# First pass: one buffer per hidden quarter for the gated product, with its reuse wait rewritten, and part of the vector engine's trip order rearranged

A Trainium2 kernel in raw Bass, reviewed for correctness before it was run.

## The reference

~~~python
import numpy as np
import jax
import jax.numpy as jnp
def _softmax(x, axis=-1):
    return jax.nn.softmax(x, axis=axis)
def _gelu(x):
    return jax.nn.gelu(x, approximate=True)
def _silu(x):
    return jax.nn.silu(x)
def _sigmoid(x):
    return jax.nn.sigmoid(x)
def _layernorm(x, axis=-1, eps=1e-05):
    m = jnp.mean(x, axis=axis, keepdims=True)
    v = jnp.var(x, axis=axis, keepdims=True)
    return (x - m) / jnp.sqrt(v + eps)
def _scatter_add(tgt, idx, src, axis=0):
    return tgt.at[idx].add(src)
def _segment_sum(src, seg, n):
    return jax.ops.segment_sum(src, seg, n)
kernel_name = 'mk_sandwich_d1_jaxref_r4_2f2326'
def setup_inputs(seed: int=0):
    np.random.seed(seed)
    _w = jnp.asarray
    def _L0_attn_setup():
        import jax, jax.numpy as jnp
        import numpy as np
        from jax import lax
        SHIFT = 1
        GAMMA = 0.25
        def q_shift_1d(x, shift=SHIFT, gamma=GAMMA):
            B, T, C = x.shape
            c1 = int(C * gamma)
            c2 = int(C * gamma * 2)
            fwd = jnp.pad(x[:, :T - shift, :c1], ((0, 0), (shift, 0), (0, 0)))
            bwd = jnp.pad(x[:, shift:, c1:c2], ((0, 0), (0, shift), (0, 0)))
            return jnp.concatenate([fwd, bwd, x[:, :, c2:]], axis=-1)
        def wkv_scan(w, u, k, v):
            B, T, C = k.shape
            ew = jnp.exp(w)
            def step(carry, kv):
                a, b = carry
                kt, vt = kv
                eku = jnp.exp(u + kt)
                out = (a + eku * vt) / (b + eku)
                ek = jnp.exp(kt)
                return ((a * ew + ek * vt, b * ew + ek), out)
            k_t = jnp.moveaxis(k, 1, 0)
            v_t = jnp.moveaxis(v, 1, 0)
            init = (jnp.zeros((B, C), k.dtype), jnp.zeros((B, C), k.dtype))
            _, ys = lax.scan(step, init, (k_t, v_t))
            return jnp.moveaxis(ys, 0, 1)
        key = jax.random.key(seed)
        ks = jax.random.split(key, 10)
        B, T, C = (8, 1024, 256)
        s = 1.0 / np.sqrt(C)
        return {'x': jax.random.normal(ks[0], (B, T, C), jnp.float32), 'Wk': jax.random.normal(ks[1], (C, C), jnp.float32) * s, 'Wv': jax.random.normal(ks[2], (C, C), jnp.float32) * s, 'Wr': jax.random.normal(ks[3], (C, C), jnp.float32) * s, 'Wo': jax.random.normal(ks[4], (C, C), jnp.float32) * s, 'spatial_decay': jax.random.normal(ks[5], (C,), jnp.float32), 'spatial_first': jax.random.normal(ks[6], (C,), jnp.float32), 'mix_k': jax.random.uniform(ks[7], (C,), jnp.float32), 'mix_v': jax.random.uniform(ks[8], (C,), jnp.float32), 'mix_r': jax.random.uniform(ks[9], (C,), jnp.float32)}
    _L0_attn_in = _L0_attn_setup()
    def _L0_ffn_setup():
        import jax, jax.numpy as jnp
        import numpy as np
        DIM = 256
        INTER = 256
        E = 8
        TOPK = 2
        ROUTE_SCALE = 1.0
        SHARED_INTER = 512
        B, S = (4, 512)
        def _moe_forward(x, gate_w, gate_b, w1, b1, w3, b3, w2, b2, ws1, bs1, ws3, bs3, ws2, bs2):
            Bq, Sq, D = x.shape
            xt = x.reshape(-1, D)
            logits = (xt @ gate_w.T + gate_b).astype(jnp.float32)
            scores = jax.nn.softmax(logits, axis=-1)
            top_w, top_i = jax.lax.top_k(scores, TOPK)
            weights = (top_w * ROUTE_SCALE).astype(x.dtype)
            gate_dense = jnp.sum(jax.nn.one_hot(top_i, E, dtype=x.dtype) * weights[..., None], axis=1)
            def expert(w1e, b1e, w3e, b3e, w2e, b2e):
                h = jax.nn.silu(xt @ w1e.T + b1e) * (xt @ w3e.T + b3e)
                return h @ w2e.T + b2e
            outs = jax.vmap(expert)(w1, b1, w3, b3, w2, b2)
            y = jnp.einsum('etd,te->td', outs, gate_dense)
            z = jax.nn.silu(xt @ ws1.T + bs1) * (xt @ ws3.T + bs3) @ ws2.T + bs2
            return (y + z).reshape(Bq, Sq, D)
        key = jax.random.key(seed)
        ks = jax.random.split(key, 10)
        def w(k, shape, scale=0.02):
            return jax.random.normal(k, shape, jnp.float32) * scale
        return {'x': jax.random.normal(ks[0], (B, S, DIM), jnp.float32), 'gate_w': w(ks[1], (E, DIM)), 'gate_b': jnp.zeros((E,), jnp.float32), 'w1': w(ks[2], (E, INTER, DIM)), 'b1': jnp.zeros((E, INTER), jnp.float32), 'w3': w(ks[3], (E, INTER, DIM)), 'b3': jnp.zeros((E, INTER), jnp.float32), 'w2': w(ks[4], (E, DIM, INTER)), 'b2': jnp.zeros((E, DIM), jnp.float32), 'ws1': w(ks[5], (SHARED_INTER, DIM)), 'bs1': jnp.zeros((SHARED_INTER,), jnp.float32), 'ws3': w(ks[6], (SHARED_INTER, DIM)), 'bs3': jnp.zeros((SHARED_INTER,), jnp.float32), 'ws2': w(ks[7], (DIM, SHARED_INTER)), 'bs2': jnp.zeros((DIM,), jnp.float32)}
    _L0_ffn_in = _L0_ffn_setup()
    _d = {'L0_attn_x': _L0_attn_in['x'], 'L0_attn_Wk': _L0_attn_in['Wk'], 'L0_attn_Wv': _L0_attn_in['Wv'], 'L0_attn_Wr': _L0_attn_in['Wr'], 'L0_attn_Wo': _L0_attn_in['Wo'], 'L0_attn_spatial_decay': _L0_attn_in['spatial_decay'], 'L0_attn_spatial_first': _L0_attn_in['spatial_first'], 'L0_attn_mix_k': _L0_attn_in['mix_k'], 'L0_attn_mix_v': _L0_attn_in['mix_v'], 'L0_attn_mix_r': _L0_attn_in['mix_r'], 'L0_ffn_gate_w': _L0_ffn_in['gate_w'], 'L0_ffn_gate_b': _L0_ffn_in['gate_b'], 'L0_ffn_w1': _L0_ffn_in['w1'], 'L0_ffn_b1': _L0_ffn_in['b1'], 'L0_ffn_w3': _L0_ffn_in['w3'], 'L0_ffn_b3': _L0_ffn_in['b3'], 'L0_ffn_w2': _L0_ffn_in['w2'], 'L0_ffn_b2': _L0_ffn_in['b2'], 'L0_ffn_ws1': _L0_ffn_in['ws1'], 'L0_ffn_bs1': _L0_ffn_in['bs1'], 'L0_ffn_ws3': _L0_ffn_in['ws3'], 'L0_ffn_bs3': _L0_ffn_in['bs3'], 'L0_ffn_ws2': _L0_ffn_in['ws2'], 'L0_ffn_bs2': _L0_ffn_in['bs2']}
    _x0 = _d['L0_attn_x']
    _d['L0_attn_x'] = jax.random.normal(jax.random.fold_in(jax.random.key(seed), 1), (16, 512, 256), dtype=_x0.dtype)
    del _x0
    return _d
def reference(L0_attn_x, L0_attn_Wk, L0_attn_Wv, L0_attn_Wr, L0_attn_Wo, L0_attn_spatial_decay, L0_attn_spatial_first, L0_attn_mix_k, L0_attn_mix_v, L0_attn_mix_r, L0_ffn_gate_w, L0_ffn_gate_b, L0_ffn_w1, L0_ffn_b1, L0_ffn_w3, L0_ffn_b3, L0_ffn_w2, L0_ffn_b2, L0_ffn_ws1, L0_ffn_bs1, L0_ffn_ws3, L0_ffn_bs3, L0_ffn_ws2, L0_ffn_bs2):
    def _L0_attn_ref(x, Wk, Wv, Wr, Wo, spatial_decay, spatial_first, mix_k, mix_v, mix_r):
        import jax, jax.numpy as jnp
        import numpy as np
        from jax import lax
        SHIFT = 1
        GAMMA = 0.25
        def q_shift_1d(x, shift=SHIFT, gamma=GAMMA):
            B, T, C = x.shape
            c1 = int(C * gamma)
            c2 = int(C * gamma * 2)
            fwd = jnp.pad(x[:, :T - shift, :c1], ((0, 0), (shift, 0), (0, 0)))
            bwd = jnp.pad(x[:, shift:, c1:c2], ((0, 0), (0, shift), (0, 0)))
            return jnp.concatenate([fwd, bwd, x[:, :, c2:]], axis=-1)
        def wkv_scan(w, u, k, v):
            B, T, C = k.shape
            ew = jnp.exp(w)
            def step(carry, kv):
                a, b = carry
                kt, vt = kv
                eku = jnp.exp(u + kt)
                out = (a + eku * vt) / (b + eku)
                ek = jnp.exp(kt)
                return ((a * ew + ek * vt, b * ew + ek), out)
            k_t = jnp.moveaxis(k, 1, 0)
            v_t = jnp.moveaxis(v, 1, 0)
            init = (jnp.zeros((B, C), k.dtype), jnp.zeros((B, C), k.dtype))
            _, ys = lax.scan(step, init, (k_t, v_t))
            return jnp.moveaxis(ys, 0, 1)
        B, T, C = x.shape
        xx = q_shift_1d(x)
        xk = x * mix_k + xx * (1.0 - mix_k)
        xv = x * mix_v + xx * (1.0 - mix_v)
        xr = x * mix_r + xx * (1.0 - mix_r)
        k = jnp.einsum('btc,oc->bto', xk, Wk)
        v = jnp.einsum('btc,oc->bto', xv, Wv)
        r = jnp.einsum('btc,oc->bto', xr, Wr)
        sr = jax.nn.sigmoid(r)
        wkv_out = wkv_scan(spatial_decay / T, spatial_first / T, k, v)
        return jnp.einsum('btc,oc->bto', sr * wkv_out, Wo)
    def _L0_ffn_ref(x, gate_w, gate_b, w1, b1, w3, b3, w2, b2, ws1, bs1, ws3, bs3, ws2, bs2):
        import jax, jax.numpy as jnp
        import numpy as np
        DIM = 256
        INTER = 256
        E = 8
        TOPK = 2
        ROUTE_SCALE = 1.0
        SHARED_INTER = 512
        B, S = (4, 512)
        def _moe_forward(x, gate_w, gate_b, w1, b1, w3, b3, w2, b2, ws1, bs1, ws3, bs3, ws2, bs2):
            Bq, Sq, D = x.shape
            xt = x.reshape(-1, D)
            logits = (xt @ gate_w.T + gate_b).astype(jnp.float32)
            scores = jax.nn.softmax(logits, axis=-1)
            top_w, top_i = jax.lax.top_k(scores, TOPK)
            weights = (top_w * ROUTE_SCALE).astype(x.dtype)
            gate_dense = jnp.sum(jax.nn.one_hot(top_i, E, dtype=x.dtype) * weights[..., None], axis=1)
            def expert(w1e, b1e, w3e, b3e, w2e, b2e):
                h = jax.nn.silu(xt @ w1e.T + b1e) * (xt @ w3e.T + b3e)
                return h @ w2e.T + b2e
            outs = jax.vmap(expert)(w1, b1, w3, b3, w2, b2)
            y = jnp.einsum('etd,te->td', outs, gate_dense)
            z = jax.nn.silu(xt @ ws1.T + bs1) * (xt @ ws3.T + bs3) @ ws2.T + bs2
            return (y + z).reshape(Bq, Sq, D)
        return _moe_forward(x, gate_w, gate_b, w1, b1, w3, b3, w2, b2, ws1, bs1, ws3, bs3, ws2, bs2)
    x = L0_attn_x
    x = x + _layernorm(_L0_attn_ref(_layernorm(x, axis=-1), L0_attn_Wk, L0_attn_Wv, L0_attn_Wr, L0_attn_Wo, L0_attn_spatial_decay, L0_attn_spatial_first, L0_attn_mix_k, L0_attn_mix_v, L0_attn_mix_r), axis=-1)
    x = x + _layernorm(_L0_ffn_ref(_layernorm(x, axis=-1), L0_ffn_gate_w, L0_ffn_gate_b, L0_ffn_w1, L0_ffn_b1, L0_ffn_w3, L0_ffn_b3, L0_ffn_w2, L0_ffn_b2, L0_ffn_ws1, L0_ffn_bs1, L0_ffn_ws3, L0_ffn_bs3, L0_ffn_ws2, L0_ffn_bs2), axis=-1)
    return x
_drawn_inputs = setup_inputs
def setup_inputs(seed=0):
    import zlib
    import numpy as np
    out = dict(_drawn_inputs(seed))
    spreads = {'L0_ffn_gate_b': (0.0, 0.1),
     'L0_ffn_b1': (0.0, 0.8),
     'L0_ffn_b3': (0.0, 0.8),
     'L0_ffn_b2': (0.0, 0.1),
     'L0_ffn_bs1': (0.0, 0.1),
     'L0_ffn_bs3': (0.0, 0.1),
     'L0_ffn_bs2': (0.0, 0.1)}
    factors = {'L0_attn_spatial_first': 200.0}
    for name, (base, spread) in spreads.items():
        noise = np.random.default_rng([zlib.crc32(name.encode()), seed]).standard_normal(out[name].shape)
        drawn = base * np.exp(spread * noise) if base else spread * noise
        out[name] = jnp.asarray(drawn.astype(out[name].dtype))
    for name, factor in factors.items():
        out[name] = (out[name] * factor).astype(out[name].dtype)
    return out
~~~

## The kernel before

This version passed the check below.

Parts that the change does not touch are left out, as marked.

~~~python
from contextlib import ExitStack
import concourse.bass as bass
from concourse import mybir
F32 = mybir.dt.float32
F32R = mybir.dt.float32r
ALU = mybir.AluOpType
ACT = mybir.ActivationFunctionType
P = 128
EPS = 1e-5
NOBODY = 1e9
def inside(s, n):
    return not isinstance(s, int) or 0 <= s < n
def wait(eng, sem, count):
    if not isinstance(count, int) or count > 0:
        eng.wait_ge(sem, count)
def hold(pool, scratch, held, step, *waits):
    for sem, count in waits:
        wait(pool, sem, count)
    wait(pool, held, step)
    pool.tensor_tensor(scratch[:, 0:1], scratch[:, 1:2], scratch[:, 1:2], ALU.add).then_inc(held, 1)
SCALES = 4
HALF, PER_ROW, EPSILON, MINUS_HALF = range(4)
# ... lines 23 to 26 left out
def layernorm_scales(pool, consts, stats, sums, half_diff, var, mean, rstd, ordered, s, ready, negative=False):
    pool.tensor_tensor(sums[:, :, :], stats[:, :, 1:3], stats[:, :, 4:6], ALU.add)
    pool.tensor_tensor(half_diff[:, :], stats[:, :, 1], stats[:, :, 4], ALU.subtract).then_inc(ordered, 1)
    pool.wait_ge(ordered, s * SCALES + 1)
    pool.tensor_tensor(mean[:, :], sums[:, :, 0], consts[:, MINUS_HALF if negative else HALF, :], ALU.mult)
# ... lines 32 to 50 left out
def split_weights(nc, attn_w, mix, ffn_w, gate_w, w_hi, w_lo, wo_hi, wo_lo, w13, w2, gw):
    K, V, R = range(3)
    HERE, SHIFT, REST = range(3)
    CC, C = attn_w.shape[2:]
    W13 = w13["hi"].shape[1] * w13["hi"].shape[2] * w13["hi"].shape[3]
    with ExitStack() as ctx:
        def sb(name, shape, dt=F32):
            return ctx.enter_context(nc.sbuf_tensor(f"w_{name}", shape, dt))
        def sem(name):
            return ctx.enter_context(nc.semaphore(f"w_{name}"))
# ... lines 61 to 86 left out
        def _(act):
            act.wait_ge(ffn_in, 32)
            act.activation(flat(w13["hi"][:, :, :, :]), ffn_raw[:, 0:W13], ACT.Copy).then_inc(ffn_hi_ready, 1)
            act.activation(flat(w2["hi"][:, :, :]), ffn_raw[:, W13:], ACT.Copy).then_inc(ffn_hi_ready, 1)
            act.activation(gw["hi"][:, :, :], gw_raw[:, :, :], ACT.Copy).then_inc(ffn_hi_ready, 1)
            act.wait_ge(mixed_ready, 1)
            act.activation(w_hi[:, :, :, :], w_mixed[:, :, :, :], ACT.Copy).then_inc(hi_ready, 1)
            act.activation(wo_hi[:, :, :], w_raw[:, 3, :, :], ACT.Copy).then_inc(hi_ready, 1)
        @block.gpsimd
        def _(pool):
            pool.wait_ge(ffn_hi_ready, 3)
            pool.tensor_tensor(flat(w2["lo"][:, :, :]), ffn_raw[:, W13:], words(flat(w2["hi"][:, :, :])), ALU.subtract)
            pool.tensor_tensor(gw["lo"][:, :, :], gw_raw[:, :, :], words(gw["hi"][:, :, :]), ALU.subtract)
        @block.vector
        def _(dve):
# ... lines 102 to 113 left out
            dve.tensor_tensor(flat(w13["lo"][:, :, :, :]), ffn_raw[:, 0:W13], words(flat(w13["hi"][:, :, :, :])),
                              ALU.subtract)
            dve.wait_ge(hi_ready, 2)
            dve.tensor_tensor(w_lo[:, :, :, :], w_mixed[:, :, :, :], words(w_hi[:, :, :, :]), ALU.subtract)
            dve.tensor_tensor(wo_lo[:, :, :], w_raw[:, 3, :, :], words(wo_hi[:, :, :]), ALU.subtract)
def first_pass(nc, x, attn_w, mix, decay, first, ident, tri, ones, ffn_w, shared_biases, gate_w, gate_b, rank_start,
               earlier, region_start, numbers, logits, rank, count, x1_dram, shared_y, slots_x):
    SEQS, T, C = x.shape
    SUBS = T // P
    ROW = slots_x.shape[1]
    CC = C // P
    SHIFTED = C // 4
    Q = shared_biases.shape[2]
    E = gate_w.shape[2]
    assert CC == 2 and SUBS == 4 and 2 * SHIFTED == P and T == 512 and SEQS % 2 == 0 and Q == 4
    K, V, R = range(3)
    HERE, SHIFT, REST = range(3)
    with ExitStack() as ctx:
        def sb(name, shape, dt=F32):
            return ctx.enter_context(nc.sbuf_tensor(f"f_{name}", shape, dt))
        def psum(name, shape):
            return ctx.enter_context(nc.psum_tensor(f"f_{name}", shape, F32))
        def sem(name):
            return ctx.enter_context(nc.semaphore(f"f_{name}"))
# ... lines 138 to 145 left out
        eye = sb("eye", [P, P])
        bias = sb("bias", [P, 2, Q])
        decay_c = sb("decay_c", [P, CC])
        first_c = sb("first_c", [P, CC])
# ... lines 150 to 152 left out
        x_in = [sb(f"x_in{p}", [P, SUBS, C]) for p in range(2)]
        x_res = [sb(f"x_res{p}", [P, SUBS, C]) for p in range(2)]
        xn = sb("xn", [P, SUBS, C])
        z_hi = sb("z_hi", [P, CC, T], F32R)
        z_lo = sb("z_lo", [P, CC, T], F32R)
        zs_hi = sb("zs_hi", [P, T], F32R)
        zs_lo = sb("zs_lo", [P, T], F32R)
        ek = [sb(f"ek{c}", [P, T]) for c in range(CC)]
        eku = [sb(f"eku{c}", [P, T]) for c in range(CC)]
        er = [sb(f"er{c}", [P, T]) for c in range(CC)]
        ekv = [sb(f"ekv{c}", [P, T]) for c in range(CC)]
        a_sum = [sb(f"a_sum{c}", [P, T + 1]) for c in range(CC)]
        b_sum = [sb(f"b_sum{c}", [P, T + 1]) for c in range(CC)]
        num = [sb(f"num{c}", [P, T]) for c in range(CC)]
        den = [sb(f"den{c}", [P, T]) for c in range(CC)]
        g = [sb(f"g{c}", [P, T]) for c in range(CC)]
        g_hi = sb("g_hi", [P, CC, T], F32R)
        g_lo = sb("g_lo", [P, CC, T], F32R)
        on = sb("on", [P, SUBS, C])
        x1 = [sb(f"x1{p}", [P, SUBS, C]) for p in range(2)]
        xf = [sb(f"xf{p}", [P, SUBS, ROW]) for p in range(2)]
        f_hi = [sb(f"f_hi{p}", [P, CC, T], F32R) for p in range(2)]
        f_lo = [sb(f"f_lo{p}", [P, CC, T], F32R) for p in range(2)]
        act_h = [sb(f"act_h{p}", [P, T]) for p in range(2)]
        h = [sb(f"h{p}", [P, T]) for p in range(2)]
        h_hi = sb("h_hi", [P, Q, T], F32R)
        h_lo = sb("h_lo", [P, Q, T], F32R)
        y = [sb(f"y{half}", [P, SUBS // 2, C]) for half in range(2)]
        tri_in = sb("tri_in", [P, P])
        ones_in = sb("ones_in", [P, P])
        tri_s = sb("tri", [P, P], F32R)
        ones_s = sb("ones", [P, P], F32R)
        gate_bias = sb("gate_bias", [P, E])
        start_s = sb("rank_start", [P, E])
        earlier_s = sb("earlier", [P, 1, E, E])
        number_s = sb("numbers", [P, SEQS * SUBS])
        lg = sb("lg", [P, SUBS, E])
        as_high = sb("as_high", [P, SUBS, E, E])
        before_it = sb("before_it", [P, SUBS, E])
        after_it = sb("after_it", [P, SUBS, E])
        rank_now = sb("rank_now", [P, SUBS, E])
        mask = sb("mask", [P, SUBS, E], F32R)
        pos = sb("pos", [P, SUBS, E])
        picked = [sb(f"picked{k}", [P, SUBS, E]) for k in range(2)]
        slot = [sb(f"slot{k}", [P, SUBS]) for k in range(2)]
        at = [[sb(f"at{p}{k}", [P, SUBS], mybir.dt.uint32) for k in range(2)] for p in range(2)]
        warm = sb("warm", [P, 2])
        scratch = sb("scratch", [P, 2])
        LN_X, LN_O, LN_X1 = range(3)
# ... lines 202 to 211 left out
        h1_ps = psum("h1_ps", [P, T])
        h3_ps = psum("h3_ps", [P, T])
        turn_ps = psum("turn_ps", [P, CC, T])
        o_ps = turn_ps[:, :, :].rearrange("p a (b n) -> p (a b) n", n=C)
# ... lines 216 to 257 left out
        h_ready = sem("h_ready")
        hhi_ready = sem("hhi_ready")
        hlo_ready = sem("hlo_ready")
        y_done = sem("y_done")
        y_read = sem("y_read")
# ... lines 263 to 275 left out
        CONSTS = 11
        RANK_STEPS, PLACE_STEPS = 6, 3
        block = ctx.enter_context(nc.Block())
        LOOP = (4, SEQS - 2)
        END = SEQS + 3
# ... lines 281 to 283 left out
        def _(sp):
            sp.dma_start(eye[:, :], ident).then_inc(consts_in, 16)
            sp.dma_start(decay_c[:, :], decay).then_inc(consts_in, 16)
            sp.dma_start(first_c[:, :], first).then_inc(consts_in, 16)
            sp.dma_start(bias[:, :, :], shared_biases).then_inc(consts_in, 16)
            sp.dma_start(tri_in[:, :], tri).then_inc(consts_in, 16)
            sp.dma_start(ones_in[:, :], ones).then_inc(consts_in, 16)
# ... lines 291 to 328 left out
        def _(pe):
# ... lines 330 to 405 left out
            def inner(s, p, q):
                if not inside(s, SEQS):
                    return
                if q == 0:
                    pe.wait_ge(flo_ready, 2 * s + 2)
                for which, out, read in ((0, h1_ps, silu_ready), (1, h3_ps, h_ready)):
                    wait(pe, read, s * Q + q)
                    n = 0
# ... lines 414 to 419 left out
            def outer(s, half):
                if not inside(s, SEQS):
                    return
                if half == 0:
                    pe.wait_ge(hlo_ready, (s + 1) * Q)
                    pe.wait_ge(counts_read, min(s + 2, SEQS) if isinstance(s, int) else s + 2)
                else:
                    pe.wait_ge(y_read, 2 * s + 1)
                for j in range(SUBS // 2):
                    n = 0
                    at = (half * (SUBS // 2) + j) * P
                    for q in range(Q):
                        for a, b in ((h_hi, w2["hi"]), (h_lo, w2["hi"]), (h_hi, w2["lo"])):
                            last = pe.matmul(y_ps[:, j, :], a[:, q, at:at + P], b[:, q, :],
                                             start=(n == 0), stop=(n == 3 * Q - 1))
# ... lines 435 to 453 left out
        def _(act):
# ... lines 455 to 458 left out
            def exps(s, c):
# ... lines 460 to 463 left out
                act.activation(ek[c][:, :], k_ps[:, :], ACT.Exp).then_inc(exps_ready, 1)
                act.activation(eku[c][:, :], k_ps[:, :], ACT.Exp, bias=u[:, c:c + 1]).then_inc(exps_ready, 1)
                act.activation(er[c][:, :], r_ps[:, :], ACT.Exp, scale=-1.0).then_inc(exps_ready, 1)
            def prepare(i, which, function):
                wait(act, warmed, 2 * (i + 1) + which)
                act.activation(warm[:, 1:2], warm[:, 0:1], function).then_inc(warmed, 1)
            def high(s):
# ... lines 471 to 474 left out
                if not isinstance(s, int) or s > 0:
                    act.wait_ge(zs_ready, 64 * s)
                act.activation(z_hi[:, :, :], turn_ps[:, :, :], ACT.Copy).then_inc(zhi_ready, 1)
            def g_high(s, c):
                if not inside(s, SEQS):
                    return
                act.wait_ge(g_ready, 2 * s + c + 1)
                wait(act, o_done, s)
                act.activation(g_hi[:, c, :], g[c][:, :], ACT.Copy).then_inc(ghi_ready, 1)
            def normalise_x1(s, p):
                if not inside(s, SEQS):
# ... lines 486 to 488 left out
                wait(act, f_turned, 2 * s - 2)
                for j in range(SUBS):
                    last = act.activation(xf[p][:, j, 0:C], x1[p][:, j, :], ACT.Identity, bias=offset[p][:, j:j + 1],
                                          scale=rstd[LN_X1][p][:, j:j + 1])
                last.then_inc(xf_ready, 1)
            def f_high(s, p, c):
                if not inside(s, SEQS):
                    return
                act.wait_ge(f_turned, 2 * s + c + 1)
                wait(act, inner_done, (s - 1) * Q)
                wait(act, logits_done, s - 1)
                act.activation(f_hi[p][:, c, :], shared_ps[:, :], ACT.Copy).then_inc(fhi_ready, 1)
            def silu(s, q):
                if not inside(s, SEQS):
                    return
                act.wait_ge(inner_done, s * Q + q + 1)
                wait(act, h_ready, s * Q + q - 1)
                act.activation(act_h[q % 2][:, :], h1_ps[:, :], ACT.Silu, bias=bias[:, 0, q:q + 1])\
                    .then_inc(silu_ready, 1)
            def h_high(s, q):
                if not inside(s, SEQS):
                    return
                act.wait_ge(h_ready, s * Q + q + 1)
                wait(act, y_done, 2 * s)
                act.activation(h_hi[:, q, :], h[q % 2][:, :], ACT.Copy).then_inc(hhi_ready, 1)
            def read_y(s, half):
                if not inside(s, SEQS):
                    return
                act.wait_ge(y_done, 2 * s + half + 1)
                if not isinstance(s, int) or s > 0:
                    act.wait_ge(y_stored[half], 16 * s)
                act.activation(y[half][:, :, :], y_ps, ACT.Copy).then_inc(y_read, 1)
            def body(i, par):
                h_high(i - 3, 3)
                exps(i, 0)
                f_high(i - 2, par, 1)
                exps(i, 1)
                prepare(i, 0, ACT.Silu)
                silu(i - 2, 0)
                g_high(i, 0)
                read_y(i - 3, 0)
                silu(i - 2, 1)
                read_y(i - 3, 1)
                h_high(i - 2, 0)
                h_high(i - 2, 1)
                silu(i - 2, 2)
                high(i + 1)
                normalise_x1(i - 1, 1 - par)
                h_high(i - 2, 2)
# ... lines 538 to 543 left out
        def _(dve):
# ... lines 545 to 561 left out
            def normalise(k, s, p, out, src):
                dve.wait_ge(rstd_ready[k], s + 1)
                for j in range(SUBS):
                    last = dve.tensor_scalar(out[:, j, :], src[:, j, :], mean[k][p][:, j:j + 1],
                                             rstd[k][p][:, j:j + 1], ALU.subtract, ALU.mult)
                return last
            def moments_x(s, p):
# ... lines 569 to 575 left out
            def low(s):
                if inside(s, SEQS):
                    dve.wait_ge(zhi_ready, s + 1)
                    dve.tensor_tensor(z_lo[:, :, :], turn_ps[:, :, :], z_hi[:, :, :].bitcast(F32),
                                      ALU.subtract).then_inc(zlo_ready, 1)
            def scans(s, c):
                if not inside(s, SEQS):
                    return
# ... lines 584 to 607 left out
                dve.wait_ge(rec_ready, 3 * s + n)
                wait(dve, glo_ready, 2 * s + c - 1)
                dve.tensor_tensor(g[c][:, :], num[c][:, :], den[c][:, :], ALU.mult).then_inc(g_ready, 1)
            def moments_o(s, p):
                if inside(s, SEQS):
                    dve.wait_ge(o_done, s + 1)
                    moments(LN_O, s, p, o_ps)
            def normalise_o(s, p):
                if inside(s, SEQS):
                    wait(dve, x1_ready, s)
                    normalise(LN_O, s, p, on, o_ps).then_inc(on_ready, 1)
            def moments_x1(s, p):
                if inside(s, SEQS):
                    dve.wait_ge(x1_ready, s + 1)
                    moments(LN_X1, s, p, x1[p])
            def f_low(s, p, c):
                if inside(s, SEQS):
                    dve.wait_ge(fhi_ready, 2 * s + c + 1)
                    dve.tensor_tensor(f_lo[p][:, c, :], shared_ps[:, :], f_hi[p][:, c, :].bitcast(F32),
                                      ALU.subtract).then_inc(flo_ready, 1)
            def product(s, q):
                if not inside(s, SEQS):
                    return
                dve.wait_ge(silu_ready, s * Q + q + 1)
                wait(dve, hlo_ready, s * Q + q - 1)
                dve.scalar_tensor_tensor(out=h[q % 2][:, :], in0=h3_ps[:, :], scalar=bias[:, 1, q:q + 1],
                                         in1=act_h[q % 2][:, :], op0=ALU.add, op1=ALU.mult).then_inc(h_ready, 1)
            def by_rows(v, n):
                return v[:, None, :].to_broadcast([P, SUBS, n])
            def rank_experts(s):
                if not inside(s, SEQS):
                    return
                tiles = bass.ds(s * SUBS, SUBS)
                def then(ins, n):
                    ins.then_inc(ranking, 1)
                    dve.wait_ge(ranking, s * RANK_STEPS + n)
                dve.wait_ge(logits_done, s + 1)
                dve.tensor_tensor(lg[:, :, :], logits_ps, by_rows(gate_bias, E), ALU.add).then_inc(logits_read, 1)
                dve.wait_ge(logits_read, s + 1)
                then(dve.tensor_tensor(as_high[:, :, :, :], lg[:, :, None, :].to_broadcast([P, SUBS, E, E]),
                                       lg[:, :, :, None].to_broadcast([P, SUBS, E, E]), ALU.is_ge), 1)
                then(dve.tensor_tensor(as_high[:, :, :, :], as_high[:, :, :, :],
                                       earlier_s[:, :, :, :].to_broadcast([P, SUBS, E, E]), ALU.mult), 2)
                dve.tensor_reduce(before_it[:, :, :], as_high[:, :, :, :], mybir.AxisListType.X, ALU.add)
                then(dve.tensor_reduce(after_it[:, :, :], as_high[:, :, :, :].rearrange("p j a b -> p j b a"),
                                       mybir.AxisListType.X, ALU.add), 3)
                then(dve.tensor_tensor(before_it[:, :, :], before_it[:, :, :], after_it[:, :, :], ALU.subtract), 4)
                then(dve.tensor_tensor(rank_now[:, :, :], before_it[:, :, :], by_rows(start_s, E), ALU.add), 5)
                dve.tensor_scalar(mask[:, :, :], rank_now[:, :, :], 2.0, None, ALU.is_lt).then_inc(mask_ready, 1)
                dve.tensor_copy(rank[:, tiles, :], rank_now[:, :, :])
# ... lines 658 to 666 left out
                dve.tensor_tensor(count[:, :], count[:, :], total_ps, ALU.add).then_inc(counts_read, 1)
                for k in range(2):
                    last = dve.scalar_tensor_tensor(out=picked[k][:, :, :], in0=rank_now[:, :, :], scalar=float(k),
                                                    in1=pos[:, :, :], op0=ALU.is_equal, op1=ALU.mult)
                then(last, 2)
                for k in range(2):
                    last = dve.tensor_reduce(slot[k][:, :], picked[k][:, :, :], mybir.AxisListType.X, ALU.add)
                then(last, 3)
                wait(dve, sent[p], landed(s - 2, p, 2 * SUBS))
                for k in range(2):
                    dve.tensor_copy(at[p][k][:, :], slot[k][:, :])
                dve.tensor_copy(xf[p][:, :, C + 1], slot[0][:, :])
                dve.tensor_copy(xf[p][:, :, C], number_s[:, bass.ds(s * SUBS, SUBS)]).then_inc(at_ready, 1)
            def body(i, par):
                product(i - 3, 3)
                moments_x(i + 1, 1 - par)
                f_low(i - 2, par, 1)
                scans(i, 0)
                rank_experts(i - 2)
                moments_o(i - 1, 1 - par)
                denominator(i, 0)
                invert(i, 0, slice(0, T))
                gate(i, 0, 1)
                place(i - 2, par)
                product(i - 2, 0)
                normalise_o(i - 1, 1 - par)
                normalise_x(i + 1, 1 - par)
                scans(i, 1)
                moments_x1(i - 1, 1 - par)
                product(i - 2, 1)
                denominator(i, 1)
                invert(i, 1, slice(0, T // 2))
                product(i - 2, 2)
                low(i + 1)
                invert(i, 1, slice(T // 2, T))
                gate(i, 1, 3)
                f_low(i - 1, 1 - par, 0)
            steps(dve, body, -1, *LOOP, END)
        @block.gpsimd
        def _(pool):
            scale_constants(pool, scale_c, C, consts_done)
            pool.wait_ge(zs_cleared, 1)
            pool.memset(scratch[:, :], 0.0).then_inc(scratch_ready, 1)
            pool.memset(warm[:, :], 0.0).then_inc(scratch_ready, 1)
            pool.wait_ge(scratch_ready, 1)
            def inverse_std(k, s, p):
                if not inside(s, SEQS):
                    return
                pool.wait_ge(stats_ready[k], s + 1)
                if k == LN_X1:
                    wait(pool, xf_ready, s - 1)
                layernorm_scales(pool, scale_c, stats[k][p], sums[k][p], half_diff[k][p], var[k][p], mean[k][p],
# ... lines 719 to 724 left out
                if not inside(s, SEQS):
                    return
                pool.wait_ge(scans_ready, 2 * s + c + 1)
                pool.tensor_tensor(num[c][:, :], num[c][:, :], a_sum[c][:, 0:T], ALU.add)
                wait(pool, g_ready, 2 * s + c - 1)
                pool.tensor_tensor(den[c][:, :], b_sum[c][:, 0:T], eku[c][:, :], ALU.add).then_inc(bd_ready, 1)
            def g_low(s, c):
                if not inside(s, SEQS):
                    return
                pool.wait_ge(ghi_ready, 2 * s + c + 1)
                pool.tensor_tensor(g_lo[:, c, :], g[c][:, :], g_hi[:, c, :].bitcast(F32), ALU.subtract)\
                    .then_inc(glo_ready, 1)
            def add_x(s, p):
                if not inside(s, SEQS):
                    return
                pool.wait_ge(on_ready, s + 1)
                pool.wait_ge(res_loaded[p], landed(s, p))
                wait(pool, x1_stored[p], landed(s - 2, p))
                wait(pool, xf_ready, s - 1)
                pool.tensor_tensor(x1[p][:, :, :], on[:, :, :], x_res[p][:, :, :], ALU.add).then_inc(x1_ready, 1)
            def h_low(s, q):
                if not inside(s, SEQS):
                    return
                pool.wait_ge(hhi_ready, s * Q + q + 1)
                pool.tensor_tensor(h_lo[:, q, :], h[q % 2][:, :], h_hi[:, q, :].bitcast(F32), ALU.subtract)\
                    .then_inc(hlo_ready, 1)
            def send(s, p, k, tiles):
                if not inside(s, SEQS):
                    return
                for j in tiles:
                    pool.indirect_dma_start(out=slots_x[:, :],
                                            out_offset=bass.IndirectOffsetOnAxis(ap=at[p][k][:, j:j + 1], axis=0),
                                            in_=xf[p][:, j, :], in_offset=None).then_inc(sent[p], 16)
            def body(i, par):
                h_low(i - 3, 3)
                send(i - 3, 1 - par, 1, (0, 1, 2, 3))
                running_sums(i, 0)
                inverse_std(LN_O, i - 1, 1 - par)
                inverse_std(LN_X, i + 1, 1 - par)
                add_x(i - 1, 1 - par)
                if inside(i - 2, SEQS):
                    hold(pool, scratch, held, i - 2, (at_ready, i - 1))
                send(i - 2, par, 0, (0, 1))
                running_sums(i, 1)
                inverse_std(LN_X1, i - 1, 1 - par)
                h_low(i - 2, 0)
                h_low(i - 2, 1)
                g_low(i, 0)
                send(i - 2, par, 0, (2, 3))
# ... lines 774 to 776 left out
def expert_tiles(nc, tiles, parts, slots, dst, weights, biases, ident, own_rows, tile_of, logits, rank, gates):
    C = dst.shape[1]
    ROW = slots.shape[1]
    CC, SUBS = C // P, 4
    T = SUBS * P
    INNER = parts * P
    W13, W2 = 2 * CC * INNER, parts * C
    E = biases.shape[0]
    with ExitStack() as ctx:
        def sb(label, shape, dt=F32):
            return ctx.enter_context(nc.sbuf_tensor(f"e_{label}", shape, dt))
        def psum(label, shape):
            return ctx.enter_context(nc.psum_tensor(f"e_{label}", shape, F32))
        def sem(label):
            return ctx.enter_context(nc.semaphore(f"e_{label}"))
# ... lines 792 to 796 left out
        w2_lo = [sb(f"w2_lo{p}", [P, parts, C], F32R) for p in range(2)]
        bias = [sb(f"bias{p}", [P, 2, parts]) for p in range(2)]
        x_in = [sb(f"x_in{p}", [P, SUBS, ROW]) for p in range(2)]
        z_hi = [sb(f"z_hi{p}", [P, CC, T], F32R) for p in range(2)]
        z_lo = [sb(f"z_lo{p}", [P, CC, T], F32R) for p in range(2)]
        act_h = [sb(f"act_h{p}", [P, T]) for p in range(2)]
        h = [sb(f"h{p}", [P, T]) for p in range(2)]
        h_hi = [sb(f"h_hi{p}", [P, parts, T], F32R) for p in range(2)]
        h_lo = [sb(f"h_lo{p}", [P, parts, T], F32R) for p in range(2)]
        y = [sb(f"y{p}", [P, SUBS, C]) for p in range(2)]
        NT = logits.shape[1]
# ... lines 808 to 818 left out
        h1_ps = [psum(f"h1_ps{p}", [P, T]) for p in range(2)]
        h3_ps = [psum(f"h3_ps{p}", [P, T]) for p in range(2)]
        y_ps = psum("y_ps", [P, SUBS, C])
        shifted_ready = sem("shifted_ready")
# ... lines 823 to 837 left out
        h_ready = sem("h_ready")
        hhi_ready = sem("hhi_ready")
        hlo_ready = sem("hlo_ready")
        y_done = sem("y_done")
        y_read = sem("y_read")
# ... lines 843 to 849 left out
        LOOP = (4, tiles - tiles % 2 - 2)
# ... lines 851 to 853 left out
        def _(sp):
            sp.dma_start(eye[:, :], ident).then_inc(consts_in, 16)
            sp.dma_start(own_s[:, :], own_rows).then_inc(consts_in, 16)
            def body(i, par):
# ... lines 858 to 869 left out
                if inside(n, tiles):
                    p = 1 - par
                    e = sp.value_load(tile_of["expert"][0:1, bass.ds(n, 1)], min_val=0, max_val=E - 1)
                    wait(sp, h_ready, (n - 1) * parts)
                    sp.dma_start(bias[p][:, :, :], biases[bass.ds(e, 1), :, :, :]
                                 .rearrange("a p b c -> p (a b) c")).then_inc(bias_loaded[p], 16)
            steps(sp, body, -2, *LOOP, tiles)
# ... lines 877 to 879 left out
        def _(pe):
# ... lines 881 to 891 left out
            def inner(s, p, q):
# ... lines 893 to 898 left out
                wait(pe, h_ready, s * parts + q - 1)
                for which, out in ((0, h1_ps[q % 2]), (1, h3_ps[q % 2])):
                    n = 0
                    for c in range(CC):
# ... lines 903 to 907 left out
            def outer(s, p):
                if not inside(s, tiles):
                    return
                pe.wait_ge(hlo_ready, (s + 1) * parts)
                wait(pe, y_read, s)
                pe.wait_ge(w2_split, s + 1)
                for j in range(SUBS):
                    n = 0
                    for q in range(parts):
                        for a, b in ((h_hi, w2_hi), (h_lo, w2_hi), (h_hi, w2_lo)):
                            last = pe.matmul(y_ps[:, j, :], a[p][:, q, j * P:(j + 1) * P], b[p][:, q, :],
                                             start=(n == 0), stop=(n == 3 * parts - 1))
# ... lines 920 to 931 left out
        def _(act):
            def high_w13(s, p):
# ... lines 934 to 936 left out
                wait(act, h13_done, (s - 1) * parts)
                act.activation(flat(w13_hi[p][:, :, :, :]), w_raw[p][:, 0:W13], ACT.Copy).then_inc(w13_high, 1)
            def high_w2(s, p):
                if not inside(s, tiles):
                    return
                wait(act, y_done, s - 1)
                act.activation(flat(w2_hi[p][:, :, :]), w_raw[p][:, W13:W13 + W2], ACT.Copy).then_inc(w2_high, 1)
            def high(s, p):
                if not inside(s, tiles):
                    return
                act.wait_ge(turned, s + 1)
                wait(act, h13_done, (s - 1) * parts)
                act.activation(z_hi[p][:, :, :], turn_ps[:, :, :], ACT.Copy).then_inc(zhi_ready, 1)
            def silu(s, p, q):
                if not inside(s, tiles):
# ... lines 952 to 954 left out
                wait(act, h_ready, s * parts + q - 1)
                act.activation(act_h[q % 2][:, :], h1_ps[q % 2][:, :], ACT.Silu, bias=bias[p][:, 0, q:q + 1])\
                    .then_inc(silu_ready, 1)
            def h_high(s, p, q):
# ... lines 959 to 961 left out
                wait(act, y_done, s - 1)
                act.activation(h_hi[p][:, q, :], h[q % 2][:, :], ACT.Copy).then_inc(hhi_ready, 1)
            def body(i, par):
                if isinstance(i, int) and i == 1:
# ... lines 966 to 978 left out
        def _(dve):
            dve.wait_ge(consts_in, 32)
            def low(s, p):
                if inside(s, tiles):
                    dve.wait_ge(zhi_ready, s + 1)
                    dve.tensor_tensor(z_lo[p][:, :, :], turn_ps[:, :, :], words(z_hi[p][:, :, :]), ALU.subtract)\
                        .then_inc(zlo_ready, 1)
            def low_w13(s, p):
# ... lines 987 to 989 left out
                dve.tensor_tensor(flat(w13_lo[p][:, :, :, :]), w_raw[p][:, 0:W13],
                                  words(flat(w13_hi[p][:, :, :, :])), ALU.subtract).then_inc(w13_split, 1)
            def low_w2(s, p):
                if not inside(s, tiles):
                    return
                dve.wait_ge(w2_high, s + 1)
                dve.tensor_tensor(flat(w2_lo[p][:, :, :]), w_raw[p][:, W13:W13 + W2],
                                  words(flat(w2_hi[p][:, :, :])), ALU.subtract).then_inc(w2_split, 1)
            def product(s, p, q):
                if not inside(s, tiles):
                    return
                dve.wait_ge(silu_ready, s * parts + q + 1)
                wait(dve, hlo_ready, s * parts + q - 1)
                dve.scalar_tensor_tensor(out=h[q % 2][:, :], in0=h3_ps[q % 2][:, :], scalar=bias[p][:, 1, q:q + 1],
                                         in1=act_h[q % 2][:, :], op0=ALU.add, op1=ALU.mult).then_inc(h_ready, 1)
            def read_y(s, p):
# ... lines 1006 to 1027 left out
            def shift_logits():
                dve.tensor_reduce(top[:, :], logits[:, :, :], mybir.AxisListType.X, ALU.max).then_inc(shifted_ready, 1)
                dve.wait_ge(shifted_ready, 1)
                dve.tensor_tensor(prob[:, :, :], logits[:, :, :], top[:, :, None].to_broadcast([P, NT, E]),
                                  ALU.subtract).then_inc(shifted_ready, 1)
            def read_rows(s, p):
                if not inside(s, tiles):
# ... lines 1035 to 1065 left out
        def _(pool):
            def h_low(s, p, q):
                if not inside(s, tiles):
                    return
                pool.wait_ge(hhi_ready, s * parts + q + 1)
                pool.tensor_tensor(h_lo[p][:, q, :], h[q % 2][:, :], words(h_hi[p][:, q, :]), ALU.subtract)\
                    .then_inc(hlo_ready, 1)
            def send(s, p):
                if not inside(s, tiles):
# ... lines 1075 to 1087 left out
def close_routing(nc, count, tile_of, limits, region_start, tile_slots, SLOT_TILE, slots_x):
    E = count.shape[1]
    TILES = tile_of["expert"].shape[1]
    STEPS = limits.shape[1]
    ROW = slots_x.shape[1]
    REGION = slots_x.shape[0] // (E + 1)
    with ExitStack() as ctx:
        def sb(label, shape, dt=F32):
            return ctx.enter_context(nc.sbuf_tensor(f"r_{label}", shape, dt))
        def sem(label):
            return ctx.enter_context(nc.semaphore(f"r_{label}"))
# ... lines 1099 to 1139 left out
        def _(dve):
# ... lines 1141 to 1148 left out
            dve.memset(one[:, :], 1.0)
            then(dve.tensor_tensor(tokens_of[:, :], count[:, :], region_s[:, :], ALU.subtract))
            then(dve.tensor_tensor(over[:, :, :], tokens_of[:, :, None].to_broadcast([P, E, STEPS]),
                                   limits_s[:, None, :].to_broadcast([P, E, STEPS]), ALU.is_gt))
# ... lines 1153 to 1158 left out
            then(dve.tensor_tensor(ended[:, :, :], slots_at, ends[:, None, 1:E + 1].to_broadcast([P, TILES, E]),
                                   ALU.is_ge))
            then(dve.tensor_tensor(at_tile[:, :, :], began[:, :, :], ended[:, :, :], ALU.subtract))
            then(dve.tensor_tensor(shift[:, :], region_s[:, :], ends[:, 0:E], ALU.subtract))
            then(dve.tensor_tensor(began[:, :, :], shift[:, None, :].to_broadcast([P, TILES, E]),
# ... lines 1164 to 1171 left out
def combine(nc, x1_dram, shared, expert_y, gates, out_biases, ident, out):
    C = x1_dram.shape[1]
    SUBS = 4
    T = SUBS * P
    tiles = x1_dram.shape[0] // T
    G = gates["all"].shape[2]
    with ExitStack() as ctx:
        def sb(label, shape, dt=F32):
            return ctx.enter_context(nc.sbuf_tensor(f"c_{label}", shape, dt))
        def sem(label):
            return ctx.enter_context(nc.semaphore(f"c_{label}"))
# ... lines 1183 to 1200 left out
        gt_ps = [ctx.enter_context(nc.psum_tensor(f"c_gt_ps{p}", [P, T], F32)) for p in range(2)]
        b_ps = [ctx.enter_context(nc.psum_tensor(f"c_b_ps{p}", [P, SUBS, C], F32)) for p in range(2)]
# ... lines 1203 to 1221 left out
        LOOP = (4, tiles - 2)
# ... lines 1223 to 1238 left out
        def _(pe):
            pe.wait_ge(consts_in, 32)
            def turn(s, p):
# ... lines 1242 to 1247 left out
                last.then_inc(gt_turned, 1)
            def bias(s, p):
                if not inside(s, tiles):
                    return
# ... lines 1252 to 1262 left out
        def _(act):
            def body(i, par):
                n = i + 1
                if inside(n, tiles):
                    act.wait_ge(gt_turned, n + 1)
                    wait(act, b_done, n - 1)
                    act.activation(gt[1 - par][:, :], gt_ps[1 - par][0:G, :], ACT.Copy).then_inc(gt_ready, 1)
                if inside(i, tiles):
                    wait(act, res_ready, i - 1)
# ... lines 1272 to 1341 left out
SLOT_TILE = 512
def sandwich(nc, x, attn_w, mix, decay, first, ident, tri, ones, limits, rank_start, earlier, region_start, tile_slots, own_rows,
             ffn_w, expert_biases, shared_biases, gate_w, gate_b, out_biases, numbers, out):
    B, T, C = x.shape
    TOKENS = B * T
    E = gate_w.shape[2]
    EXPERTS_W = 6 * C * (C // P) // 2
    TILES = (2 * TOKENS + E * (SLOT_TILE - 1)) // SLOT_TILE
    assert TILES == tile_slots.shape[1]
    COLS = ffn_w.shape[1]
    x1_dram = nc.dram_tensor("x1_dram", (B, T, C), F32, kind="Internal").ap()
    slots_x = nc.dram_tensor("slots_x", ((E + 1) * (TOKENS + SLOT_TILE), C + 2), F32, kind="Internal").ap()
    expert_y = nc.dram_tensor("expert_y", (2 * TOKENS, C), F32, kind="Internal").ap()
    shared_y = nc.dram_tensor("shared_y", (TOKENS, C), F32, kind="Internal").ap()
    tokens = "b t c -> (b t) c"
    with ExitStack() as ctx:
        def sb(label, shape, dt=F32):
            return ctx.enter_context(nc.sbuf_tensor(label, shape, dt))
        NT = TOKENS // P
# ... lines 1361 to 1376 left out
def kernel(**inputs):
# ... lines 1378 to 1418 left out
    for name in arrays:
        a = arrays[name] = _np.ascontiguousarray(arrays[name])
        args[name] = nc.dram_tensor(name, a.shape, _mybir.dt.from_np(a.dtype), kind="ExternalInput").ap()
    args["out"] = nc.dram_tensor("out", arrays["x"].shape, _mybir.dt.float32, kind="ExternalOutput").ap()
# ... lines 1423 to 1426 left out
~~~

## The change

The gated hidden activation `h` gets one buffer for each of the four hidden quarters instead of two alternating ones. The vector engine's `product` then waits only for the previous sequence's low-part subtraction of the same quarter, not for one made two quarters earlier in the same trip. In the vector body, `normalise_o` moves ahead of the first product so that the residual add starts sooner. `scans(i, 1)` moves ahead of `normalise_x` so that GpSimd gets its running sums earlier.

~~~diff
--- before.py
+++ after.py
@@ -173,9 +173,9 @@
         xf = [sb(f"xf{p}", [P, SUBS, ROW]) for p in range(2)]
         f_hi = [sb(f"f_hi{p}", [P, CC, T], F32R) for p in range(2)]
         f_lo = [sb(f"f_lo{p}", [P, CC, T], F32R) for p in range(2)]
         act_h = [sb(f"act_h{p}", [P, T]) for p in range(2)]
-        h = [sb(f"h{p}", [P, T]) for p in range(2)]
+        h = [sb(f"h{q}", [P, T]) for q in range(Q)]
         h_hi = sb("h_hi", [P, Q, T], F32R)
         h_lo = sb("h_lo", [P, Q, T], F32R)
         y = [sb(f"y{half}", [P, SUBS // 2, C]) for half in range(2)]
         tri_in = sb("tri_in", [P, P])
@@ -509,9 +509,9 @@
                 if not inside(s, SEQS):
                     return
                 act.wait_ge(h_ready, s * Q + q + 1)
                 wait(act, y_done, 2 * s)
-                act.activation(h_hi[:, q, :], h[q % 2][:, :], ACT.Copy).then_inc(hhi_ready, 1)
+                act.activation(h_hi[:, q, :], h[q][:, :], ACT.Copy).then_inc(hhi_ready, 1)
             def read_y(s, half):
                 if not inside(s, SEQS):
                     return
                 act.wait_ge(y_done, 2 * s + half + 1)
@@ -628,10 +628,10 @@
             def product(s, q):
                 if not inside(s, SEQS):
                     return
                 dve.wait_ge(silu_ready, s * Q + q + 1)
-                wait(dve, hlo_ready, s * Q + q - 1)
-                dve.scalar_tensor_tensor(out=h[q % 2][:, :], in0=h3_ps[:, :], scalar=bias[:, 1, q:q + 1],
+                wait(dve, hlo_ready, (s - 1) * Q + q + 1)
+                dve.scalar_tensor_tensor(out=h[q][:, :], in0=h3_ps[:, :], scalar=bias[:, 1, q:q + 1],
                                          in1=act_h[q % 2][:, :], op0=ALU.add, op1=ALU.mult).then_inc(h_ready, 1)
             def by_rows(v, n):
                 return v[:, None, :].to_broadcast([P, SUBS, n])
             def rank_experts(s):
@@ -687,12 +687,12 @@
                 denominator(i, 0)
                 invert(i, 0, slice(0, T))
                 gate(i, 0, 1)
                 place(i - 2, par)
+                normalise_o(i - 1, 1 - par)
                 product(i - 2, 0)
-                normalise_o(i - 1, 1 - par)
+                scans(i, 1)
                 normalise_x(i + 1, 1 - par)
-                scans(i, 1)
                 moments_x1(i - 1, 1 - par)
                 product(i - 2, 1)
                 denominator(i, 1)
                 invert(i, 1, slice(0, T // 2))
@@ -745,9 +745,9 @@
             def h_low(s, q):
                 if not inside(s, SEQS):
                     return
                 pool.wait_ge(hhi_ready, s * Q + q + 1)
-                pool.tensor_tensor(h_lo[:, q, :], h[q % 2][:, :], h_hi[:, q, :].bitcast(F32), ALU.subtract)\
+                pool.tensor_tensor(h_lo[:, q, :], h[q][:, :], h_hi[:, q, :].bitcast(F32), ALU.subtract)\
                     .then_inc(hlo_ready, 1)
             def send(s, p, k, tiles):
                 if not inside(s, SEQS):
                     return
~~~

## The check

The check is the build for the chip, then a run in the instruction-level simulator with its race detector on. The run must end, and the outputs must be finite and agree with the reference within bounds. The ways it can end:

A. it passes
B. a data race: two accesses to the same memory (SBUF, PSUM or DRAM) that nothing orders, a PSUM bank conflict among them
C. a semaphore race: a wait that different increments can meet, or an increment or clear that is not ordered with a wait and can change what the wait sees
D. deadlock or hang: instructions wait on each other for ever, whether the build finds the cycle, the simulator stops, or the run times out
E. NaN or inf turns up in an output or on the way
F. wrong values: finite, but they differ from the reference by more than the check allows
G. a read of memory that was never written or still holds another tile's data, or an access out of bounds
H. the build refuses the kernel: no space, an operand or instruction that the hardware rules do not allow, or a check of the builder such as low-precision accumulation
I. the chip stops the program with an error

## The review, before the run

**Reuse of `h`.** `product(s, q)` writes `h[q]`. ACT reads it in `h_high` and GpSimd in `h_low`.
- Write before read: `act.wait_ge(h_ready, s * Q + q + 1)`, then `pool.wait_ge(hhi_ready, s * Q + q + 1)`.
- Read before the next write: `wait(dve, hlo_ready, (s - 1) * Q + q + 1)`. `h_low` increments once per (s, q) in order, so this count is exactly `h_low(s-1, q)`. That call had itself waited for `h_high(s-1, q)`, so both readers are covered.
- Numbers: s=0 gives q-3, at most 0, so `wait` emits nothing. s=1, q=0 gives 1, and s=1, q=3 gives 4. In the loop i ≥ 4, so the smallest s is 1 and every runtime count is positive.
- All three uses of `h` moved to `h[q]`.

**Buffers that kept two copies.** `act_h[q % 2]` is still guarded by `wait(act, h_ready, s * Q + q - 1)` in `silu`. `h3_ps` is guarded by PE's `h_ready` wait in `inner`.

**Order formerly implied by the stronger wait.** The old wait told the vector engine that GpSimd had reached `h_low(s, q-2)`. Later users have their own orders.
- `h_hi[:, q]` is rewritten after `y_done >= 2*s`. `outer(s-1)` had waited for `hlo_ready >= s*Q`, so the old GpSimd reads are finished.
- `h_lo` follows through `hhi_ready`.
- `stats[LN_X1][p]` is rewritten after `x1_ready >= s+1`. That `add_x` follows `inverse_std(LN_X1, s-2)` on GpSimd.
- `a_sum`, `b_sum` and `den` go through `bd_ready` and `g_ready`; `g` goes through `glo_ready`.

**Moving `normalise_o`.** It needs `rstd_ready[LN_O]`. GpSimd's path there ends with `running_sums(i, 0)` then `inverse_std(LN_O, i-1)`, which need `scans(i, 0)` and `moments_o(i-1)`. Both are earlier on the vector engine, and nothing there needs `product(i-2, 0)`. `on` is guarded by `x1_ready >= s`. The visible `on_ready` user, `add_x`, touches no product buffer.

**Moving `scans(i, 1)`.** It needs `exps(i, 1)` and `v_ps`. The old order already ran `product(i-2, 0)` before `normalise_x(i+1)`. That product needs `silu(i-2, 0)`, which follows `exps(i, 1)` on ACT. So the k and r projections of (i, 1) cannot depend on `xn(i+1)`. The v projection should sit beside them, but PE's body is not shown. If v came after the transpose of `xn(i+1)`, PE and the vector engine would wait on each other.

`xn` itself stays safe. `low(i)` in the previous trip waited for `zhi_ready`, which follows PE's transpose of the old `xn`. `moments_x1`, and the GpSimd work it waits for, needs nothing that the swap moved later.

**Trip cycles.** The new counts refer to GpSimd's trip i-1 or earlier: `product(i-2, 2)` needs `h_low(i-3, 2)`, and `product(i-3, 3)` needs `h_low(i-4, 3)`. The change removes a same-trip wait and adds none.

**Semaphore increments.** Counts per trip are unchanged. `hlo_ready` comes only from GpSimd and `h_ready` only from the vector engine.

**Space.** Two more [128, 512] fp32 buffers add 4096 bytes per partition. The visible `first_pass` buffers come to about 153,000 bytes with the addition. Split weights add about 47,000, if `w_hi` and `w_lo` are nine [128, 256] blocks each. Statistics, `logits`, `rank`, gates and tile tables bring it to roughly 209,000. The Trainium skill's page "SBUF — State Buffer" gives about 208 KiB usable, or 212,992 bytes. It fits, but narrowly, and some allocations are hidden.

**PSUM, shapes, numerics.** No PSUM tensor changes. `normalise_o` still reads `o_ps` after `moments_o` waited for `o_done`, and before `normalise_x` makes the next `xn`. `Q` is defined before the list, the new names are distinct, every tile is fully written before use, and the arithmetic is identical.

Least trusted: the SBUF total, then the hidden position of the v projection on PE.

A 81%, B 4%, C 1%, D 4%, E 1%, F 1%, G 1%, H 6%, I 1%

Forecast: A

## The result

The version passed the check.

## An earlier try

An earlier version of this change failed with a data race:

~~~text
RaceCondition: Single-core race (core 0)
WRITE(f_h0) without proper synchronization with prior op READ(f_h0) which is Pool instruction #109, but this WRITE is only synchronized with Pool instructions through #98.
Prior Instruction I-4351 :  PL TensorTensor wait:S[f_hhi_ready]>=1 out=[dt.float32r@f_h_lo_set:[[2048, 128], [1, 512]]] in=[dt.float32@f_h0_set:[[512, 128], [1, 512]], dt.float32@f_h_hi_set:[[2048, 128], [1, 512]]] op=AluOpType.subtract  update:S[f_hlo_ready]++1
Current Instruction I-3330 : DVE TensorScalarPtr wait:S[f_silu_ready]>=3 out=[dt.float32@f_h0_set:[[512, 128], [1, 512]]] in=[dt.float32@f_h3_ps_set:[[512, 128], [1, 512]], dt.float32@f_bias_set+6:[[8, 128], [1, 1]], dt.float32@f_act_h0_set:[[512, 128], [1, 512]]] op0=AluOpType.add reverse0=False op1=AluOpType.mult reverse1=False apply_transpose=False is_tensor_scalar_addr=False is_scalar_tensor_tensor=True is_tensor_tensor_scan=False negate_second_output=False  update:S[f_h_ready]++1
~~~

From that version to this one:

~~~diff
--- before.py
+++ after.py
@@ -504,19 +504,19 @@
                 act.wait_ge(inner_done, s * Q + q + 1)
                 wait(act, h_ready, s * Q + q - 1)
                 act.activation(act_h[q % 2][:, :], h1_ps[:, :], ACT.Silu, bias=bias[:, 0, q:q + 1])\
                     .then_inc(silu_ready, 1)
             def h_high(s, q):
                 if not inside(s, SEQS):
                     return
                 act.wait_ge(h_ready, s * Q + q + 1)
                 wait(act, y_done, 2 * s)
-                act.activation(h_hi[:, q, :], h[q % 2][:, :], ACT.Copy).then_inc(hhi_ready, 1)
+                act.activation(h_hi[:, q, :], h[q][:, :], ACT.Copy).then_inc(hhi_ready, 1)
             def read_y(s, half):
                 if not inside(s, SEQS):
                     return
                 act.wait_ge(y_done, 2 * s + half + 1)
                 if not isinstance(s, int) or s > 0:
                     act.wait_ge(y_stored[half], 16 * s)
                 act.activation(y[half][:, :, :], y_ps, ACT.Copy).then_inc(y_read, 1)
             def body(i, par):
                 h_high(i - 3, 3)
@@ -624,19 +624,19 @@
                 if inside(s, SEQS):
                     dve.wait_ge(fhi_ready, 2 * s + c + 1)
                     dve.tensor_tensor(f_lo[p][:, c, :], shared_ps[:, :], f_hi[p][:, c, :].bitcast(F32),
                                       ALU.subtract).then_inc(flo_ready, 1)
             def product(s, q):
                 if not inside(s, SEQS):
                     return
                 dve.wait_ge(silu_ready, s * Q + q + 1)
                 wait(dve, hlo_ready, (s - 1) * Q + q + 1)
-                dve.scalar_tensor_tensor(out=h[q % 2][:, :], in0=h3_ps[:, :], scalar=bias[:, 1, q:q + 1],
+                dve.scalar_tensor_tensor(out=h[q][:, :], in0=h3_ps[:, :], scalar=bias[:, 1, q:q + 1],
                                          in1=act_h[q % 2][:, :], op0=ALU.add, op1=ALU.mult).then_inc(h_ready, 1)
             def by_rows(v, n):
                 return v[:, None, :].to_broadcast([P, SUBS, n])
             def rank_experts(s):
                 if not inside(s, SEQS):
                     return
                 tiles = bass.ds(s * SUBS, SUBS)
                 def then(ins, n):
                     ins.then_inc(ranking, 1)
@@ -740,19 +740,19 @@
                 pool.wait_ge(on_ready, s + 1)
                 pool.wait_ge(res_loaded[p], landed(s, p))
                 wait(pool, x1_stored[p], landed(s - 2, p))
                 wait(pool, xf_ready, s - 1)
                 pool.tensor_tensor(x1[p][:, :, :], on[:, :, :], x_res[p][:, :, :], ALU.add).then_inc(x1_ready, 1)
             def h_low(s, q):
                 if not inside(s, SEQS):
                     return
                 pool.wait_ge(hhi_ready, s * Q + q + 1)
-                pool.tensor_tensor(h_lo[:, q, :], h[q % 2][:, :], h_hi[:, q, :].bitcast(F32), ALU.subtract)\
+                pool.tensor_tensor(h_lo[:, q, :], h[q][:, :], h_hi[:, q, :].bitcast(F32), ALU.subtract)\
                     .then_inc(hlo_ready, 1)
             def send(s, p, k, tiles):
                 if not inside(s, SEQS):
                     return
                 for j in tiles:
                     pool.indirect_dma_start(out=slots_x[:, :],
                                             out_offset=bass.IndirectOffsetOnAxis(ap=at[p][k][:, j:j + 1], axis=0),
                                             in_=xf[p][:, j, :], in_offset=None).then_inc(sent[p], 16)
             def body(i, par):
~~~

## Which parts matter

Each of these was run through the same check:

- the change without its part at lines 177 to 177 (from `h = [sb(f"h{p}", [P, T]) for p in range(2)]`) of the kernel before: was refused by the build ("IndexError: list index out of range /   line 542, in _: steps(act, body, -1, *LOOP, END) /   line 45, in steps: body(i, i % 2)")
- the change without its part at lines 513 to 513 (from `act.activation(h_hi[:, q, :], h[q % 2][:, :], ACT.Copy).then_inc(hhi_r`) of the kernel before: passed the check
- the change without its part at lines 632 to 633 (from `wait(dve, hlo_ready, s * Q + q - 1)`) of the kernel before: read memory that it had not written, or went out of bounds ("RuntimeError: Attempt to read data for sbuf tensor f_h2 (id: 83) accessed memory that's uninitialized")

## Why

**The new buffers and the new wait fit together.** `product(s, q)` now writes `h[q]`, which was last read by `h_low(s-1, q)`. GpSimd increments `hlo_ready` once per (s, q) in order, so that read is increment number (s-1)·4 + q + 1. This is exactly the count in `wait(dve, hlo_ready, (s - 1) * Q + q + 1)`.

ACT's read is covered by the same wait. `h_low` first waits for `hhi_ready`, which `h_high` of the same quarter increments. For s=0 the count is at most 0 and `wait` emits nothing, which is right because every `h[q]` is then fresh.

**The earlier try decides what the wait depends on.** That version had the four-entry list and the new wait, but indexed `h[q % 2]` in all three users. The reported write waits for `S[f_silu_ready]>=3`, which counts out to `product(0, 2)`. The reported read waits for `S[f_hhi_ready]>=1`, which is `h_low(0, 0)`.

The wait count for `product(0, 2)` is (0-1)·4 + 3 = -1, so no wait was emitted, yet both instructions used `f_h0`. In later sequences it would have been 4s-1, while `h_low(s, 0)` is increment 4s+1, so the wait is two short. The relaxed wait is right only for four distinct buffers in use. The old count, `s * Q + q - 1`, matched two.

**The parts left out.**
- Without the four-entry list, the build stops with `list index out of range`, because `h[2]` does not exist.
- Without the change to `product`, `h[2]` is never written, and the simulator refuses the read of `f_h2`.
- Without the change in `h_high`, the check still passes. ACT would then take `h_hi` of quarters 2 and 3 from `h[0]` and `h[1]`.

A likely reason for that last pass is that `h_low` computes `h[q]` minus whatever `h_hi` holds. The sum of the two parts stays close to `h[q]`. The product omits only `h_lo` times `w2["lo"]`, plus the rounding of a now large `h_lo`. No order is lost either: `product(s+1, 0)` waits for `silu(s+1, 0)`, which follows `h_high(s, 3)` in ACT's body. So the pass does not show that ACT reads the right quarter; the line `h[q][:, :]` does.

**The other buffers around the product.** `act_h[q % 2]` keeps `wait(act, h_ready, s * Q + q - 1)`. `h3_ps` keeps PE's `wait(pe, read, s * Q + q)`. Neither relied on the relaxed wait.

**The rearranged vector trip.** In code order, `scans(i, 0)` and `moments_o(i-1)` stand before `normalise_o(i-1)` on the vector engine. On GpSimd, `running_sums(i, 0)` stands before `inverse_std(LN_O, i-1)`. `normalise_o` waits for that GpSimd step, and the vector work that the shown code makes the step wait for stands earlier in the vector engine's order. `scans(i, 1)` now precedes `normalise_x(i+1)`, and the passing run shows that no cycle arises. The new `hlo_ready` count is two lower than the old one, so it adds no wait.

**Not settled.** Leaving out only the reordering, only the `h_low` index, or only the wait was not run. How often the new wait is the sole order is also open. In the middle trips `normalise_o` already waits for a GpSimd step that follows `h_low(i-3, 3)` in code order. The margin of SBUF space is unknown; the build only shows that it fits.

## On a chip

The pass shows order under the race detector and agreement within the check's bounds, but no chip run is shown, so timing and any gain from the rearrangement are open. The simulator's rounding of the float32r parts and its Silu values may differ from the silicon's; the Trainium skill's page "ScalarE: Activation LUTs" says activations are piecewise cubics and not exact to fp32, and nothing shown compares the two for this kernel.

## The review in hindsight

The forecast was right. The deciding step was matching the count in `wait(dve, hlo_ready, (s - 1) * Q + q + 1)` to `h_low(s-1, q)` and then checking that "All three uses of `h` moved to `h[q]`." The earlier try failed on exactly that second point, so the two together were the right pair to check.

The review also tested counts at s=0 and s=1 and looked for order that the stronger wait had supplied by accident. That was another way such a relaxation could have broken.

Its two low-trust places, the SBUF total and the unseen v projection, both held. It kept 6% for a refused build on an estimate of roughly 209,000 bytes of about 208 KiB. The build accepted the kernel, which confirms that it fits but not the estimate.

One limit the review did not note: the old `q % 2` index left in `h_high` alone would have passed the check, as the left-out run shows. Against that slip the check gave no protection, and reading the index did.

## What to carry to other kernels

When a buffer gets more copies and its reuse wait is relaxed, check that the index in the writer and in every reader changed with it, and work the wait count out as the number of the read it must cover. The earlier try had the longer list and the relaxed wait but the old `q % 2` index, and it raced in the first sequence. With a high and low split, a high part taken from the wrong buffer can be absorbed by the low part, and the run without that part passed here, so check those indices by reading.
